# A change to a kernel

A Trainium2 kernel in raw Bass. Each change is traced through the code before it is run; then its result is given, and at the end why.

## The inputs

The reference program's inputs, by name, type and shape:

~~~text
x: float32 [32, 128, 128]
ctx_1024: float32 [32, 77, 128]
mask_BxS2_bk0: bool [32, 77]
L0_attn_qkv_w: float32 [384, 128]
L0_attn_qkv_b: float32 [384]
L0_attn_proj_w: float32 [128, 128]
L0_attn_proj_b: float32 [128]
L0_xattn_rms_scale: float32 [128]
L0_xattn_q_w: float32 [4, 128, 32]
L0_xattn_kv_w: float32 [2, 1, 128, 32]
L0_xattn_out_w: float32 [4, 32, 128]
L0_ffn_clip_x: float32 [1]
L0_ffn_clip_down: float32 [1]
L0_ffn_w_gate: float32 [352, 128]
L0_ffn_w_up: float32 [352, 128]
L0_ffn_w_down: float32 [128, 352]
L1_attn_Wq: float32 [128, 128]
L1_attn_bq: float32 [128]
L1_attn_Wk: float32 [128, 128]
L1_attn_bk: float32 [128]
L1_attn_Wv: float32 [128, 128]
L1_attn_bv: float32 [128]
L1_xattn_ln1_w: float32 [128]
L1_xattn_ln1_b: float32 [128]
L1_xattn_ln2_w: float32 [128]
L1_xattn_ln2_b: float32 [128]
L1_xattn_Wq: float32 [128, 1024]
L1_xattn_Wkv: float32 [128, 2048]
L1_xattn_Wo: float32 [1024, 128]
L1_ffn_attn_mask: bool [512, 512]
L1_ffn_Wg: float32 [128, 16]
L1_ffn_Wq: float32 [16, 128, 64]
L1_ffn_bq: float32 [16, 64]
L1_ffn_Wkv: float32 [16, 128, 128]
L1_ffn_bkv: float32 [16, 128]
L1_ffn_Wo: float32 [16, 64, 128]
L1_ffn_bo: float32 [128]
L1_ffn_ln_g: float32 [128]
L1_ffn_ln_b: float32 [128]
L2_attn_Wq: float32 [128, 128]
L2_attn_Wk: float32 [128, 128]
L2_attn_Wv: float32 [128, 128]
L2_attn_Wo: float32 [128, 128]
L2_attn_bo: float32 [128]
L2_xattn_Wq: float32 [128, 512]
L2_xattn_Wkv: float32 [128, 1024]
L2_xattn_null_kv: float32 [2, 64]
L2_xattn_ln_q_g: float32 [512]
L2_xattn_ln_q_b: float32 [512]
L2_xattn_ln_out_g: float32 [512]
L2_xattn_ln_out_b: float32 [512]
L2_xattn_Wout: float32 [512, 128]
L2_ffn_shared_gate: float32 [256, 128]
L2_ffn_shared_up: float32 [256, 128]
L2_ffn_shared_down: float32 [128, 256]
L2_ffn_gate_w: float32 [8, 128, 256]
L2_ffn_up_w: float32 [8, 128, 256]
L2_ffn_down_w: float32 [8, 256, 128]
L2_ffn_router_w: float32 [8, 128]
L2_ffn_routing_bias: float32 [8]
L3_attn_W_DQ: float32 [128, 32]
L3_attn_b_DQ: float32 [32]
L3_attn_W_UQ: float32 [32, 1024]
L3_attn_b_UQ: float32 [1024]
L3_attn_W_DKV: float32 [128, 32]
L3_attn_b_DKV: float32 [32]
L3_attn_W_UK: float32 [32, 1024]
L3_attn_b_UK: float32 [1024]
L3_attn_W_UV: float32 [32, 1024]
L3_attn_b_UV: float32 [1024]
L3_attn_W_QR: float32 [32, 256]
L3_attn_b_QR: float32 [256]
L3_attn_W_KR: float32 [128, 32]
L3_attn_b_KR: float32 [32]
L3_attn_W_O: float32 [1024, 128]
L3_attn_b_O: float32 [128]
L3_xattn_Wv: float32 [8, 8]
L3_xattn_Wk: float32 [8, 8]
L3_xattn_Wq: float32 [8, 8]
L3_xattn_Wo: float32 [128, 128]
L3_xattn_bo: float32 [128]
L3_ffn_router_w: float32 [8, 128]
L3_ffn_w_gate: float32 [8, 128, 256]
L3_ffn_w_up: float32 [8, 128, 256]
L3_ffn_w_down: float32 [8, 256, 128]
~~~

## The kernel

This version passes the check below. Parts that the changes do not touch are left out, as marked.

~~~python
import numpy as np
from contextlib import ExitStack
import concourse.bass as bass
import concourse.mybir as mybir
F32 = mybir.dt.float32
BF16 = mybir.dt.bfloat16
U8 = mybir.dt.uint8
U32 = mybir.dt.uint32
I32 = mybir.dt.int32
ALU = mybir.AluOpType
ACT = mybir.ActivationFunctionType
AX = mybir.AxisListType
REDUCE_MAX = bass.bass_isa.ReduceOp.max
B, S, D = 32, 128, 128
SC = 77
# ... lines 16 to 19 left out
        self.sem, self.n = scope.semaphore(name), per_step
        scope.signals.append(self)
    def wait(self, eng, t, k):
        eng.wait_ge(self.sem, t * self.n + (k + 1))
    def wait_steps(self, eng, t):
        eng.wait_ge(self.sem, t * self.n + 1)
# ... lines 26 to 29 left out
        self.passed = self.semaphore("waits_passed")
        return self
    def sb(self, name, shape, dt=F32):
        return self.stack.enter_context(self.nc.sbuf_tensor(f"{self.name}_{name}", shape, dt))
    def ps(self, name, shape, dt=F32):
        return self.stack.enter_context(self.nc.psum_tensor(f"{self.name}_{name}", shape, dt))
    def semaphore(self, name):
        sem = self.nc.alloc_semaphore(f"{self.name}_{name}")
        self.sems.append(sem)
        return sem
    def counter(self, name, per_step=1):
        return Signal(self, name, per_step)
    def begin(self):
        for s in self.signals:
            self.nc.gpsimd.sem_inc(s.sem, 1)
        self.signals.clear()
        self.nc.all_engine_barrier()
# ... lines 47 to 51 left out
def settle(eng, passed):
    eng.sem_inc(passed, 1)
# ... lines 54 to 72 left out
        def _(dve):
            dve.wait_ge(made, 4)
            nc.vector.reduce_sum(c["mask8"][:, :], c["head_mask"][:, :, :], axis=AX.X)
    nc.clear_and_free_semaphores([made])
    nc.all_engine_barrier()
def normalize(nc, c, name, src, P, dstT, stages, scale=None, shift=None, token_out=None,
              loads=None):
    G, W = 8, 4
# ... lines 81 to 92 left out
        ps = [sc.ps(f"tp{i}", [128, 512]) for i in range(2)]
# ... lines 94 to 129 left out
            def _(sp):
                if loads:
                    loads["dma"](sp)
# ... lines 133 to 237 left out
def attention(nc, c, name, cfg, load, before):
    with Scope(nc, name) as sc:
        b = load(sc)
        start_loads(sc, b, before)
        H, U, TK = cfg["heads"], cfg["units"], cfg["keys"]
        NB, R = 2, min(4, U)
        LAG = 3
        WLAG = cfg["weigh_lag"]
        HU = H // U
# ... lines 247 to 249 left out
        KC = len(kchunks)
# ... lines 251 to 258 left out
        PT_sb = sc.sb("probs_t", [128, 2, HU, KC, 128])
        OT_sb = sc.sb("heads_out_t", [128, 2, WO // 128, 128])
        Sm = sc.sb("masked_scores", [128, NB, HU, TK]) if masked else None
        S_ps = [sc.ps(f"scores{i}", [128, 512]) for i in range(NB)]
        PT_ps = sc.ps("pt", [128, 512])
        O_ps = [sc.ps(f"o{i}", [128, 512]) for i in range(2)]
        pr_ps = [sc.ps(f"proj{i}", [128, 512]) for i in range(2)]
# ... lines 266 to 271 left out
        scored = sc.counter("scored", U)
        mask_part = sc.counter("mask_part", U)
        maxed = sc.counter("maxed", U)
        exped = sc.counter("exped", U)
        turned = sc.counter("turned", U)
        turned_copied = sc.counter("turned_copied", U)
        weighted = sc.counter("weighted", U)
        inverted = sc.counter("inverted", U)
        divided = sc.counter("divided", U)
        piece_copied = sc.counter("piece_copied", NP)
        out_filled = sc.counter("out_filled")
        biased = sc.counter("biased")
        added = sc.counter("added")
        loaded, nloads = b["loaded"], b["loads"]
# ... lines 286 to 307 left out
        with nc.Block() as block:
# ... lines 309 to 316 left out
                    for dst, src in b["tiles"](t, s):
# ... lines 318 to 342 left out
                    cfg["proj"](b, g, s, pr_ps[g % 2]).then_inc(projected.sem, 1)
# ... lines 344 to 350 left out
                    cfg["scores"](b, u, s, S_ps[u % NB]).then_inc(scored.sem, 1)
# ... lines 352 to 379 left out
                        last = nc.tensor.matmul(out_ps[:, 0:128], OT_sb[:, s, m, :], b["wo"](m),
                                                start=(m == 0), stop=(m == n - 1))
# ... lines 382 to 397 left out
                def before():
                    for g in range(GP):
                        proj(0, 0, g)
                def after():
                    for t, s, u in drain:
                        v = u + WLAG - LAG
                        if v < U:
                            turn(t, v)
                        weigh(t, s, u)
                    output(B - 1, (B - 1) % 2)
                steps(pe, before, slot, after)
            @block.scalar
            def _(act):
# ... lines 411 to 423 left out
                    cfg["copy"](b, g, s, pr_ps[g % 2]).then_inc(proj_copied.sem, 1)
# ... lines 425 to 433 left out
                def copy_piece(t, s, p):
# ... lines 435 to 437 left out
                    nc.scalar.activation(OT_sb[:, s, p * n:p * n + n, :], O_ps[s if NP == 1 else p][:, 0:PW],
                                         ACT.Copy).then_inc(piece_copied.sem, 1)
# ... lines 440 to 454 left out
                def before():
                    for g in range(GP):
                        copy_proj(0, 0, g)
                def after():
                    for old in drain:
                        finish(*old)
                steps(act, before, slot, after)
            @block.vector
            def _(dve):
                if "prepare_dve" in b:
                    b["prepare_dve"](dve)
                def maxima(t, s, u):
                    scored.wait(dve, t, u + 1)
                    if masked:
# ... lines 469 to 474 left out
                        src = Sm[:, u % NB, :, :]
                    else:
                        src = S_ps[u % NB][:, 0:HU * TK].rearrange("p (h k) -> p h k", h=HU)
                    nm = b["columns"](nmax, u) if "columns" in b else nmax[:, u * HU:(u + 1) * HU]
                    nc.vector.tensor_reduce(nm, src, AX.X, ALU.max, negate=True).then_inc(maxed.sem, 1)
                def copy_turned(t, u):
# ... lines 481 to 486 left out
                    else:
                        src = PT_ps[:, :].rearrange("p (h k q) -> p h k q", h=HU, k=KC)
# ... lines 489 to 491 left out
                def divide(t, s, u):
                    exped.wait(dve, t, u + 1)
                    sm = b["columns"](sums[:, s, :], u) if "columns" in b else sums[:, s, u * HU:(u + 1) * HU]
                    nc.vector.reciprocal(rsum[:, u % 2, :], sm).then_inc(inverted.sem, 1)
                    inverted.wait(dve, t, u + 1)
                    nc.vector.tensor_tensor(P_sb[:, u % R, :, :], P_sb[:, u % R, :, :],
                                            rsum[:, u % 2, :].unsqueeze(2).to_broadcast([128, HU, TK]), ALU.mult) \
                        .then_inc(divided.sem, 1)
                def add(t):
                    out_filled.wait(dve, t, 1)
                    if "bo" in b:
                        biased.wait(dve, t, 1)
                    settle(dve, sc.passed)
                    xs = c["x"][:, t, :]
                    nc.vector.tensor_tensor(xs, out_ps[:, 0:128], xs, ALU.add).then_inc(added.sem, 1)
# ... lines 507 to 509 left out
                def slot(t, s, u, first, last):
# ... lines 511 to 517 left out
                    maxima(t, s, u)
                    if post and u == cfg["post_slot"] and not last:
                        do_post(t + 1, 1 - s)
                    if u == U - 1 and not first:
                        add(t - 1)
                def after():
                    for u in (U - 2, U - 1):
                        divide(B - 1, (B - 1) % 2, u)
                    for u in range(U - LAG, U):
                        copy_turned(B - 1, u)
                    add(B - 1)
                steps(dve, (lambda: do_post(0, 0)) if post else (lambda: None), slot, after)
def loader(nc, sc, items, name="loaded"):
    loaded = sc.semaphore(name)
    def dma(sp):
        for dst, src in items:
            sp.dma_start(dst, src, allow_slow_non_contiguous=True).then_inc(loaded, 16)
    return dict(loaded=loaded, loads=len(items), dma=dma)
# ... lines 536 to 610 stand in the diff
    NQK = 128 + SC
    def load(sc):
        wq = sc.sb("wq", [128, 2, 4, 32])
        wk = sc.sb("wk", [128, 2, 4, 32])
        wv = sc.sb("wv", [128, 32])
        wo = sc.sb("wo", [128, 128])
        rms = sc.sb("rms", [128, 2])
        table = sc.sb("rope", [128, 2, NQK])
        cur = sc.sb("tile", [128, 2, NQK])
        raw = sc.sb("raw", [128, 2, NQK])
        turned = sc.sb("rotated", [128, 2, NQK])
        qk = sc.sb("qk_t", [128, 2, NQK])
        v = sc.sb("v", [SC, 2, 32])
# ... lines 624 to 626 left out
        scaled = sc.semaphore("weights_scaled")
        masks = sc.semaphore("masks_ready")
# ... lines 629 to 633 left out
        for half in range(2):
# ... lines 635 to 641 left out
        def prepare_act(act):
            nc.scalar.activation(rms[:, 1:2], rms[:, 0:1], ACT.Copy, bias=1.0).then_inc(scaled, 1)
            act.wait_ge(scaled, 1)
            for w in (wq[:, :, :, :], wk[:, :, :, :], wv[:, :]):
                last = nc.scalar.activation(w, w, ACT.Copy, scale=rms[:, 1:2])
            last.then_inc(scaled, 1)
        def prepare_dve(dve):
            dve.wait_ge(b["loaded"], 16 * b["loads"])
# ... lines 650 to 654 left out
            nc.vector.tensor_tensor(fill[:, :], fill[:, :], keep[:, :], ALU.add).then_inc(masks, 1)
            dve.wait_ge(masks, 3)
        b.update(wq=wq, wk=wk, wv=wv, cur=cur, raw=raw, turned=turned, qk=qk, vb=v, table=table,
                 prepare_act=prepare_act, prepare_dve=prepare_dve, prepared=(scaled, 2),
                 tiles=lambda t, s: [(cur[:, s, 0:128], c["nT"][:, bass.ds(t * 128, 128)]),
                                     (cur[:, s, 128:NQK], c["cT"][:, bass.ds(t * SC, SC)])],
                 mask=lambda t: (MASK_FILL, fill[:, bass.ds(t * SC, SC)]),
                 wo=lambda m: wo[:, :])
        return b
    def proj(b, g, s, bank):
# ... lines 665 to 667 left out
                nc.tensor.matmul(bank[:, o:o + 128], b["wq"][:, i, :, :].rearrange("p n h -> p (n h)"),
                                 b["cur"][:, s, 0:128], start=True, stop=True)
                last = nc.tensor.matmul(bank[:, o + 128:o + NQK], b["wk"][:, i, :, :].rearrange("p n h -> p (n h)"),
                                        b["cur"][:, s, 128:NQK], start=True, stop=True)
            return last
        return nc.tensor.matmul(bank[0:SC, 0:32], b["cur"][:, s, 128:NQK], b["wv"][:, :], start=True, stop=True)
    def copy(b, g, s, bank):
        if g == 0:
            return nc.scalar.activation(b["raw"][:, :, :], bank[:, 0:2 * NQK], ACT.Copy)
        return nc.scalar.activation(b["vb"][:, s, :], bank[0:SC, 0:32], ACT.Copy)
# ... lines 678 to 687 left out
    def scores(b, u, s, bank):
        r = slice(32 * u, 32 * u + 32)
        return nc.tensor.matmul(bank[:, 0:SC], b["qk"][r, s, 0:128], b["qk"][r, s, 128:NQK], start=True, stop=True)
    def weigh(b, h, s, bank, pts):
        return nc.tensor.matmul(bank[32 * h:32 * h + 32, 0:128], b["vb"][:, s, :], pts[0], start=True, stop=True)
# ... lines 693 to 696 left out
def l1_cross_attention(nc, c, T, before):
    H, HD = 16, 64
    NK = SC + 128
    def load(sc):
        wq = sc.sb("wq", [128, 1024])
        wkv = sc.sb("wkv", [128, 2048])
        wo = sc.sb("wo", [128, 8, 128])
        cur = sc.sb("tile", [128, 2, NK])
        q = sc.sb("q_t", [128, 2, 8, 128])
        k = sc.sb("k_t", [128, 2, 8, NK])
# ... lines 707 to 712 left out
        b.update(wq=wq, wkv=wkv, cur=cur, q=q, k=k, vb=v, columns=columns,
                 tiles=lambda t, s: [(cur[:, s, SC:NK], c["nT"][:, bass.ds(t * 128, 128)]),
                                     (cur[:, s, 0:SC], c["cT"][:, bass.ds(t * SC, SC)])],
                 wo=lambda m: wo[:, m, :])
# ... lines 717 to 721 left out
                last = nc.tensor.matmul(bank[:, m * 128:(m + 1) * 128], b["wq"][:, n * 128:(n + 1) * 128],
                                        b["cur"][:, s, SC:NK], start=True, stop=True)
# ... lines 724 to 741 left out
        part, half = (g - 6) // 2, (g - 6) % 2
        p = (SC, 128)[part]
        return nc.scalar.activation(b["vb"][0:p, s, part, half * 512:half * 512 + 512], bank[0:p, :], ACT.Copy)
    def scores(b, u, s, bank):
        r = slice(64 * (u % 2), 64 * (u % 2) + 64)
        for j in range(2):
            m = 2 * (u // 2) + j
            last = nc.tensor.matmul(bank[:, j * NK:(j + 1) * NK], b["q"][r, s, m, :], b["k"][r, s, m, :],
                                    start=True, stop=True)
        return last
    def weigh(b, h, s, bank, pts):
        r, m = 64 * (h % 2), h // 2 % 4
        for kc in range(2):
            last = nc.tensor.matmul(bank[r:r + 64, m * 128:(m + 1) * 128],
                                    b["vb"][0:(SC, 128)[kc], s, kc, h * HD:(h + 1) * HD], pts[kc],
                                    start=(kc == 0), stop=(kc == 1))
        return last
# ... lines 759 to 764 left out
def l3_attention(nc, c, T, before):
    H, DK, DC = 8, 128, 32
    DB = DC + 1
    KR = 64
    scale = float(DK + DC) ** -0.5
    with Scope(nc, "l3_prep") as pre:
# ... lines 771 to 777 left out
        filled, loaded = pre.semaphore("filled"), pre.semaphore("loaded")
        with Scope(nc, "l3_fold") as sc:
            ups = sc.sb("w_up", [DB, 3, H * DK])
            turned_w = sc.sb("w_up_t", [128, 3, H, DB])
            wo = sc.sb("wo", [128, H, 128])
            bo = sc.sb("bo", [1, 128])
            bias_row = sc.sb("bias_row", [1, 128])
            turned, copied, folded = (sc.semaphore(n) for n in ("turned", "copied", "folded"))
# ... lines 786 to 803 left out
            def dma(sp):
                sp.wait_ge(filled, 3)
                for dst, src in items:
                    sp.dma_start(dst, src, allow_slow_non_contiguous=True).then_inc(loaded, 16)
# ... lines 808 to 811 left out
            with nc.Block() as block:
                @block.tensor
                def _(pe):
                    pe.wait_ge(loaded, 16 * len(items))
# ... lines 816 to 831 left out
                    nc.tensor.matmul(b_ps[0:1, 0:128], c["ones"][0:1, 0:1], bo[:, :], start=False, stop=True) \
                        .then_inc(folded, 1)
                    pe.wait_ge(copied, 4)
                    nc.tensor.matmul(b_ps[:, 128:256], c["ones"][0:1, :], bias_row[:, :], start=True, stop=True) \
# ... lines 836 to 848 left out
        def load(sc):
            cur = sc.sb("tile", [128, 2, 128])
            cq = sc.sb("compressed_q", [DB, 128])
            kk = sc.sb("keys", [KR + 32, 2, 128])
            qq = sc.sb("queries", [KR + 32, 2, H, 128])
            v = sc.sb("values", [128, 2, DC])
            return dict(loaded=loaded, loads=len(items), dma=lambda sp: None, cur=cur, cq=cq, kk=kk, qq=qq, vb=v,
                        tiles=lambda t, s: [(cur[:, s, :], c["nT"][:, bass.ds(t * 128, 128)])],
                        wo=lambda m: wg[:, m, :], bo=bg[:, :])
        def proj(b, g, s, bank):
            if g == 0:
                nc.tensor.matmul(bank[0:DB, 0:128], wdq[:, :], b["cur"][:, s, :], start=True, stop=True)
                return nc.tensor.matmul(bank[0:KR + 32, 128:256], wdk[:, :], b["cur"][:, s, :], start=True, stop=True)
# ... lines 862 to 867 left out
        def copy(b, g, s, bank):
# ... lines 869 to 871 left out
            if g < 3:
                h = 4 * (g - 1)
                return nc.scalar.activation(b["qq"][:, s, h:h + 4, :], bank[0:KR + 32, :], ACT.Copy, scale=scale)
            return nc.scalar.activation(b["vb"][:, s, :], bank[:, 0:DC], ACT.Copy)
        def scores(b, u, s, bank):
            for j in range(2):
                last = nc.tensor.matmul(bank[:, j * 128:(j + 1) * 128], b["qq"][:, s, 2 * u + j, :], b["kk"][:, s, :],
                                        start=True, stop=True)
            return last
        def weigh(b, h, s, bank, pts):
            r = 32 * (h % 4)
            return nc.tensor.matmul(bank[r:r + 32, (h // 4) * 128:(h // 4 + 1) * 128], b["vb"][:, s, :], pts[0],
                                    start=True, stop=True)
        attention(nc, c, "l3_attn", dict(weigh_lag=3, heads=H, units=4, v_groups=(3,), keys=128, dv=DC, proj_groups=4, weigh=weigh,
                                         schedule=[[("p", 0)], [("p", 1)], [("p", 2)], [("p", 3), ("o", 0)]],
                                         key_chunks=[(0, 128)], proj=proj, copy=copy, scores=scores, first_feeds=True,
                                         unit_heads=lambda u: [2 * u + j for j in range(2)]), load,
                  lambda b: None)
def l3_cross_attention(nc, c, T, before):
    H, HD = 16, 8
    def load(sc):
# ... lines 893 to 902 stand in the diff
        items = [(wo[:, :], T["L3_xattn_Wo"]), (bo[:, :], row(T["L3_xattn_bo"]).to_broadcast([128, 128]))]
        for i, n in enumerate(("Wq", "Wk", "Wv")):
# ... lines 905 to 911 stand in the diff
                                    pattern=[[-HD, H]], channel_multiplier=1).then_inc(mask_made, 1)
            pool.wait_ge(mask_made, 2)
            nc.gpsimd.affine_select(out=diag[:, :], in_=diag[:, :], compare_op=ALU.is_ge, fill=0.0, base=HD - 1,
                                    pattern=[[HD, H]], channel_multiplier=-1).then_inc(mask_made, 1)
        def prepare_dve(dve):
            dve.wait_ge(mask_made, 3)
            dve.wait_ge(b["loaded"], 16 * b["loads"])
            for i in range(3):
                last = nc.vector.tensor_tensor(w[:, i, :].rearrange("p (h d) -> p h d", h=H),
# ... lines 921 to 954 stand in the diff
        count[0] += 1
        ins.then_inc(part, 1)
        dve.wait_ge(part, count[0])
    def bc(ap):
        return ap.unsqueeze(2).to_broadcast([128, n, m])
    src = val
    for r in range(2):
        then(nc.vector.tensor_reduce(w["top"][:, r, 0:n], src, AX.X, ALU.max))
        then(nc.vector.tensor_tensor(w["eq"], src, bc(w["top"][:, r, 0:n]), ALU.is_equal))
        then(nc.vector.tensor_scalar(w["eq"], w["eq"], -float(m), float(m), ALU.mult, ALU.add))
        then(nc.vector.tensor_tensor(w["eq"], w["eq"], first_of, ALU.add))
        then(nc.vector.tensor_reduce(w["index"][:, r, 0:n], w["eq"], AX.X, ALU.min))
        then(nc.vector.tensor_tensor(w["hot"][r], first_of, bc(w["index"][:, r, 0:n]), ALU.is_equal))
        if r == 0:
            then(nc.vector.tensor_scalar(w["rest"], w["hot"][0], -1.0e38, None, ALU.mult))
            then(nc.vector.tensor_tensor(w["rest"], w["rest"], val, ALU.add))
            src = w["rest"]
    return then
def route_and_mix(nc, c, T, name, E, sigmoid_first, router, bias, experts, before):
    shared = len(experts) > 1
    NE = E + (1 if shared else 0)
    G, N = 4, B // 4
    with Scope(nc, name) as sc:
# ... lines 978 to 981 left out
        cur = sc.sb("tiles", [128, 2, 512])
# ... lines 983 to 995 left out
        start_loads(sc, dict(dma=dma), before)
        with Scope(nc, name + "_route") as rt:
# ... lines 998 to 1000 left out
            w = dict(top=rt.sb("top", [128, 2, B]), index=rt.sb("top_index", [128, 2, B]),
                     eq=rt.sb("eq", [128, B, E])[:, :, :], rest=rt.sb("rest", [128, B, E])[:, :, :],
                     hot=[rt.sb(f"hot{i}", [128, B, E])[:, :, :] for i in range(2)])
# ... lines 1004 to 1008 left out
            index_made, values_ready, top_part, gates_ready, sig_done = (
                rt.semaphore(n) for n in ("index_made", "values_ready", "top_part", "gates_ready", "sig_done"))
            rt.begin()
            with nc.Block() as block:
                @block.gpsimd
                def _(pool):
                    nc.gpsimd.iota(iota_i[:, :, :], pattern=[[0, B], [1, E]], base=0, channel_multiplier=0) \
                        .then_inc(index_made, 1)
                @block.tensor
                def _(pe):
                    pe.wait_ge(rl["loaded"], 16 * rl["loads"])
# ... lines 1020 to 1029 left out
                                    last = nc.tensor.matmul(o, c["ones"][0:1, :], rb[:, :], start=False, stop=True)
                            last.then_inc(routed[s].sem, 1)
                @block.scalar
                def _(act):
                    with act.Fori(0, N // 2) as it:
                        routed[1].wait_steps(act, it)
                        settle(act, rt.passed)
                        nc.scalar.activation(cur[:, 1, :], c["nT"][:, bass.ds((it * 2 + 1) * 512, 512)],
                                             ACT.Copy).then_inc(tile_ready[1].sem, 1)
# ... lines 1039 to 1043 left out
                    if not sigmoid_first:
                        act.wait_ge(gates_ready, 1)
                        nc.scalar.activation(gates[:, :, :], w["top"][:, :, :], ACT.Sigmoid).then_inc(sig_done, 1)
# ... lines 1047 to 1054 left out
                        nc.vector.tensor_copy(cur[:, 0, :], c["nT"][:, bass.ds(it * 1024, 512)]) \
# ... lines 1056 to 1086 left out
        weighted = sc.counter("weighted", NE)
        added = sc.counter("added", NE)
# ... lines 1089 to 1093 left out
        def steps(eng, body, last):
            body(0, 0, True)
            with eng.Fori(0, (N - 2) // 2) as it:
                for s in range(2):
                    body(it * 2 + 1 + s, (1 + s) % 2, False)
            body(N - 1, (N - 1) % 2, False)
            last(N - 1, (N - 1) % 2)
# ... lines 1101 to 1108 left out
                    nc.gpsimd.tensor_copy(cur[:, s, :], c["nT"][:, bass.ds(t * 512, 512)]).then_inc(tile_ready.sem, 1)
# ... lines 1110 to 1155 left out
            def _(act):
                def body(t, s, first):
                    for n in range(2 * NE):
                        hidden_done.wait(act, t, n + 1)
                        two_back(h_done, act, t, n)
                        nc.scalar.activation(SG[:, n % 2, :], gu[n % 2][0][:, :], ACT.Silu).then_inc(silu_done.sem, 1)
                steps(act, body, lambda t, s: None)
# ... lines 1163 to 1195 left out
    scale = float(D) ** -0.5
    with Scope(nc, "l1_attn") as sc:
        w = sc.sb("w", [128, 3, 128])
        bq = sc.sb("bq", [128, 1])
        bk = sc.sb("bk", [128, 1])
        bv = sc.sb("bv", [1, 128])
        bq_s = sc.sb("bq_scaled", [128, 1])
        causal = sc.sb("causal", [128, 128])
        cur = sc.sb("tiles", [128, 2, 512])
        q = sc.sb("q_t", [128, 2, 512])
        k = sc.sb("k_t", [128, 2, 512])
        v = sc.sb("v", [128, 2, G, 128])
        Sm = sc.sb("masked", [128, 2, G, 128])
        P = sc.sb("probs", [128, 2, G, 128])
# ... lines 1210 to 1217 left out
        s_ps, o_ps = sc.ps("s_ps", [128, 512]), sc.ps("o_ps", [128, 512])
        names = ("tile_ready", "qk_done", "v_done", "qk_copied", "scored", "masked", "maxed", "exped", "inverted",
                 "v_scaled", "out_done", "added")
        tile_ready, qk_done, v_done, qk_copied, scored, masked_, maxed, exped, inverted, v_scaled, out_done, added = (
            sc.counter(n) for n in names)
# ... lines 1223 to 1238 left out
                    nc.gpsimd.tensor_copy(cur[:, s, :], c["nT"][:, bass.ds(t * 512, 512)]).then_inc(tile_ready.sem, 1)
# ... lines 1240 to 1316 left out
def l2_attention(nc, c, T, before):
    G, N, H = 4, B // 4, 16
# ... lines 1319 to 1469 left out
def l2_cross_attention(nc, c, T, before):
    H, HD, I = 8, 64, 512
    NK = SC + 1
# ... lines 1473 to 1751 left out
def l0_ffn(nc, c, T, before):
    QMAX, MAGIC = 127.0, 12582912.0
    I = 352
# ... lines 1755 to 1791 left out
            def _(pool):
                pool.wait_ge(scaled, 1)
                nc.gpsimd.partition_all_reduce(amax[:, 0:1], mx[:, 0:1], 128, REDUCE_MAX) \
                    .then_inc(all_max, 1)
            @block.scalar
            def _(act):
                act.wait_ge(b["loaded"], 16 * b["loads"])
                nc.scalar.activation(clip[:, :], clip[:, :], ACT.Sigmoid).then_inc(clipped, 1)
# ... lines 1800 to 1915 left out
            def _(pool):
                pool.wait_ge(scaled, 3)
                nc.gpsimd.partition_all_reduce(amax[:, 1:2], mx[:, 0:1], 128, REDUCE_MAX) \
                    .then_inc(all_max, 1)
# ... lines 1920 to 2050 left out
                def _(sp):
                    sp.dma_start(rows.rearrange("(p s) d -> p s d", s=B), tok[:, :, :]).then_inc(stored, 16)
                    sp.wait_ge(stored, 16)
                @block.gpsimd
                def _(pool):
                    nc.gpsimd.iota(iota_i[:, :, :], pattern=[[0, E], [1, B]], base=0, channel_multiplier=0)
                    nc.gpsimd.iota(base_i[:, :], pattern=[[0, 1]], base=0, channel_multiplier=B).then_inc(index_made, 1)
# ... lines 2058 to 2121 left out
                def _(pool):
                    for e in range(E):
                        for k in range(CAP):
                            nc.gpsimd.indirect_dma_start(
                                out=hg[:, e, k, :], out_offset=None, in_=rows,
                                in_offset=bass.IndirectOffsetOnAxis(ap=idx[:, e, k:k + 1], axis=0)).then_inc(gathered[e // GE], 16)
# ... lines 2128 to 2200 left out
                def _(pe):
                    pe.wait_ge(summed, 4)
                    nc.tensor.transpose(s_ps[:, :], att[:, :, :].rearrange("p n e -> p (n e)"), c["ident"][:, :]) \
                        .then_inc(turned, 1)
                    pe.wait_ge(part, 4)
                    nc.tensor.transpose(p_ps[:, :], pt[:, :], c["ident"][0:64, 0:64]).then_inc(back, 1)
                @block.scalar
                def _(act):
                    act.wait_ge(part, 2)
                    nc.scalar.activation(pt[:, :], s_ps[:, :], ACT.Exp, bias=nm[:, 0:1], scale=scale,
                                         accum_out=ssum[:, 0:1]).then_inc(exped, 1)
# ... lines 2212 to 2252 left out
                def _(sp):
                    sp.wait_ge(scattered, 16 * E * CAP)
                    sp.dma_start(tok[:, :, :], rows.rearrange("(p s) d -> p s d", s=B)).then_inc(fetched, 16)
                    sp.wait_ge(fetched, 16)
# ... lines 2257 to 2328 left out
                def _(dve):
                    gain_and_add(dve, nc.vector, part[0], slice(0, 22))
                @block.gpsimd
                def _(pool):
                    gain_and_add(pool, nc.gpsimd, part[1], slice(22, B))
def program(nc, T, out, stop):
    with ExitStack() as keep:
        def sb(name, shape, dt=F32):
            return keep.enter_context(nc.sbuf_tensor(name, shape, dt))
# ... lines 2338 to 2345 left out
            def _(sp):
                sp.dma_start(c["x"][:, :, :], T["x"].rearrange("b s d -> s b d")).then_inc(inputs_in, 16)
                sp.dma_start(c["ctx"][:, :, :], T["ctx_1024"].rearrange("b s d -> s b d")).then_inc(inputs_in, 16)
                sp.wait_ge(inputs_in, 32)
# ... lines 2350 to 2365 left out
                    def _(sp):
                        b["dma"](sp)
                        sp.wait_ge(b["loaded"], 16 * b["loads"])
# ... lines 2369 to 2394 left out
            def _(sp):
                sp.dma_start(out.rearrange("b s d -> s b d"), c["x"][:, :, :]).then_inc(stored, 16)
                sp.wait_ge(stored, 16)
# ... lines 2398 to 2430 left out
~~~

## The check

Each version is built for the chip and then run in the instruction-level simulator with its race detector on. The run must end, and the outputs must be finite and agree with the reference within bounds. A version can fail by a data race, a semaphore race, a deadlock, NaN or inf, wrong values, a read of memory that it has not written, or a refusal by the build. The simulator fills memory that was never written with NaN and refuses most reads of bytes that still belong to an earlier tile.

## Change 1, to the kernel above

~~~diff
--- before.py
+++ after.py
@@ -536,75 +536,328 @@
 def start_loads(sc, b, before):
     sc.begin()
     before(b)
-def spread_values(nc, v, s, src, keys):
-    for j in range(4):
-        last = nc.scalar.activation(v[0:keys, s, :, j, 8 * j:8 * j + 8],
-                                    src.rearrange("p (u j d) -> p u j d", j=4, d=8)[:, :, j, :], ACT.Copy)
-    return last
-def weigh_small(nc, b, h, s, bank, pts):
-    u, j = h // 4, h % 4
-    return nc.tensor.matmul(bank[32 * u:32 * u + 32, 0:128], b["vb"][:, s, u, j, :], pts[0],
-                            start=(j == 0), stop=(j == 3))
+def row(ap):
+    return ap.rearrange("(a p) -> a p", a=1)
+def column(ap):
+    return ap.rearrange("(p a) -> p a", a=1)
+def narrow_heads(nc, c, name, TK, scale, load, before):
+    J = 4
+    with Scope(nc, name) as sc:
+        b = load(sc)
+        loaded, nloads = b["loaded"], b["loads"]
+        cur = sc.sb("keys_pair", [128, 2, 2 * TK])
+        q = sc.sb("q_t", [128, 4, 128])
+        km = sc.sb("k_t", [128, 2, J, 2 * TK])
+        v = sc.sb("v", [128, 16, 160])
+        own_one = sc.sb("own_one", [128, J, 32])
+        own_row = sc.sb("own_row", [128, 32])
+        pick = sc.sb("minus_own", [128, J, TK])
+        top = sc.sb("top", [128, 2, 4, 32])
+        top_t = sc.sb("top_t", [128, 2, 128])
+        P = sc.sb("probs_t", [TK, 2, 4, J, 128])
+        rden = sc.sb("inverse_sums", [128, 2, 128])
+        OT = sc.sb("heads_out_t", [128, 2, 128])
+        zeroed = sc.semaphore("zeroed")
+        own_summed = sc.semaphore("own_summed")
+        picked = sc.semaphore("picked")
+        first_pool = b.get("prepare_pool")
+        def prepare_pool(pool):
+            nc.gpsimd.memset(v[:, :, :], 0.0)
+            nc.gpsimd.memset(top[:, :, :, :], 0.0)
+            nc.gpsimd.memset(own_one[:, :, :], 0.0).then_inc(zeroed, 1)
+            pool.wait_ge(zeroed, 1)
+            for j in range(J):
+                last = nc.gpsimd.memset(own_one[:, j, 8 * j:8 * j + 8], 1.0)
+            last.then_inc(zeroed, 1)
+            if first_pool:
+                first_pool(pool)
+        b["prepare_pool"] = prepare_pool
+        start_loads(sc, b, before)
+        S_ps = sc.ps("scores", [128, 2, 512])
+        ST_ps = sc.ps("scores_t", [128, 4, 512])
+        pr_ps = sc.ps("proj", [128, 512])
+        o_ps = sc.ps("o", [128, 512])
+        o_at, den_at = o_ps[:, 0:128], o_ps[:, 128:256]
+        top_at, out_at = S_ps[:, 0, 0:128], S_ps[:, 1, 0:128]
+        pair_ready = sc.counter("pair_ready")
+        qk_projected = sc.counter("qk_projected")
+        v_projected = sc.counter("v_projected")
+        q_copied = sc.counter("q_copied")
+        k_copied = sc.counter("k_copied")
+        v_copied = sc.counter("v_copied")
+        scored = sc.counter("scored", 2)
+        maxed = sc.counter("maxed", 2)
+        top_turned = sc.counter("top_turned")
+        top_copied = sc.counter("top_copied")
+        t_scored = sc.counter("t_scored")
+        exped = sc.counter("exped")
+        weighted = sc.counter("weighted")
+        inverted = sc.counter("inverted")
+        divided = sc.counter("divided")
+        out_filled = sc.counter("out_filled")
+        biased = sc.counter("biased")
+        added = sc.counter("added")
+        def has(t, n):
+            return not isinstance(t, int) or 0 <= t + n < B
+        def steps(eng, before, slot, after):
+            before()
+            for i in range(4):
+                slot(i, i, i // 2)
+            with eng.Fori(1, B // 4 - 1) as it:
+                for i in range(4):
+                    slot(it * 4 + i, i, it * 2 + i // 2)
+            for i in range(4):
+                slot(B - 4 + i, i, B // 2 - 2 + i // 2)
+            after()
+        sc.begin()
+        with nc.Block() as block:
+            @block.gpsimd
+            def _(pool):
+                pool.wait_ge(loaded, 16 * nloads)
+                def pair_copy(g, s):
+                    v_projected.wait_steps(pool, g - 1 if not isinstance(g, int) else max(g - 1, 0))
+                    settle(pool, sc.passed)
+                    nc.gpsimd.tensor_copy(cur[:, s, :], b["keys"](g)).then_inc(pair_ready.sem, 1)
+                def slot(t, i, g):
+                    if i % 2 == 0 and has(t, 2):
+                        pair_copy(g + 1, 1 - i // 2)
+                    settle(pool, sc.passed)
+                    nc.gpsimd.tensor_tensor(c["x"][:, t, :], c["x"][:, t, :], b["bo"], ALU.add).then_inc(biased.sem, 1)
+                steps(pool, lambda: pair_copy(0, 0), slot, lambda: None)
+            @block.tensor
+            def _(pe):
+                pe.wait_ge(loaded, 16 * nloads)
+                pe.wait_ge(picked, 1)
+                if "prepared" in b:
+                    pe.wait_ge(b["prepared"][0], b["prepared"][1])
+                def project_qk(g, s):
+                    pair_ready.wait(pe, g, 1)
+                    v_copied.wait_steps(pe, g)
+                    settle(pe, sc.passed)
+                    nc.tensor.matmul(pr_ps[:, 0:256], b["wq"], b["queries"](g), start=True, stop=True)
+                    nc.tensor.matmul(pr_ps[:, 256:256 + 2 * TK], b["wk"], cur[:, s, :], start=True, stop=True) \
+                        .then_inc(qk_projected.sem, 1)
+                def project_v(g, s):
+                    k_copied.wait(pe, g, 1)
+                    settle(pe, sc.passed)
+                    for a in range(2):
+                        last = nc.tensor.matmul(pr_ps[0:TK, a * 128:a * 128 + 128], cur[:, s, a * TK:(a + 1) * TK],
+                                                b["wv"], start=True, stop=True)
+                    last.then_inc(v_projected.sem, 1)
+                def scores(t, i, g, half):
+                    if half == 0:
+                        k_copied.wait(pe, g, 1)
+                        top_copied.wait_steps(pe, t)
+                        added.wait_steps(pe, t - 2 if not isinstance(t, int) else max(t - 2, 0))
+                    else:
+                        maxed.wait(pe, t, 1)
+                    settle(pe, sc.passed)
+                    for a in range(2):
+                        r = slice(64 * half + 32 * a, 64 * half + 32 * a + 32)
+                        last = nc.tensor.matmul(S_ps[:, a, 0:J * TK], q[r, i, :],
+                                                km[r, i // 2, :, i % 2 * TK:i % 2 * TK + TK], start=True, stop=True)
+                    last.then_inc(scored.sem, 1)
+                def turn(t, s):
+                    maxed.wait(pe, t, 2)
+                    settle(pe, sc.passed)
+                    nc.tensor.transpose(top_at, top[:, s, :, :].rearrange("p u r -> p (u r)"), c["ident"][:, :]) \
+                        .then_inc(top_turned.sem, 1)
+                def scores_t(t, i):
+                    top_copied.wait(pe, t, 1)
+                    exped.wait_steps(pe, t)
+                    settle(pe, sc.passed)
+                    for j in range(J):
+                        for u in range(4):
+                            r = slice(32 * u, 32 * u + 32)
+                            nc.tensor.matmul(ST_ps[0:TK, u, j * 128:j * 128 + 128], km[r, i // 2, j, i % 2 * TK:i % 2 * TK + TK], q[r, i, :],
+                                             start=True, stop=False)
+                        for u in range(4):
+                            r = slice(32 * u, 32 * u + 32)
+                            last = nc.tensor.matmul(ST_ps[0:TK, u, j * 128:j * 128 + 128], pick[r, j, :],
+                                                    top_t[r, i % 2, :], start=False, stop=True)
+                    last.then_inc(t_scored.sem, 1)
+                def weigh(t, i, g, half):
+                    if half == 0:
+                        exped.wait(pe, t, 1)
+                        v_copied.wait(pe, g, 1)
+                        divided.wait_steps(pe, t)
+                    settle(pe, sc.passed)
+                    for j in range(J):
+                        for u in range(4):
+                            own = own_one[0:TK, j, :] if half else v[0:TK, 4 * i + u, 32 * j:32 * j + 32]
+                            last = nc.tensor.matmul((o_at, den_at)[half][32 * u:32 * u + 32, :], own,
+                                                    P[:, i % 2, u, j, :], start=(j == 0), stop=(j == 3))
+                    if half == 1:
+                        last.then_inc(weighted.sem, 1)
+                def output(t, s):
+                    divided.wait(pe, t, 1)
+                    settle(pe, sc.passed)
+                    nc.tensor.matmul(out_at, OT[:, s, :], b["wo"], start=True, stop=True).then_inc(out_filled.sem, 1)
+                def slot(t, i, g):
+                    for half in range(2):
+                        if has(t, 1):
+                            scores(t + 1, (i + 1) % 4, g + i % 2, half)
+                        if has(t, -1):
+                            weigh(t - 1, (i - 1) % 4, g - 1 + i % 2, half)
+                    if has(t, 1):
+                        turn(t + 1, 1 - i % 2)
+                    if has(t, -2):
+                        output(t - 2, i % 2)
+                    if has(t, 2 - i % 2):
+                        if i % 2 == 0:
+                            project_qk(g + 1, 1 - i // 2)
+                        else:
+                            project_v(g + 1, 1 - i // 2)
+                    if has(t, 1):
+                        scores_t(t + 1, (i + 1) % 4)
+                def before():
+                    project_qk(0, 0)
+                    project_v(0, 0)
+                    for half in range(2):
+                        scores(0, 0, 0, half)
+                    turn(0, 0)
+                    scores_t(0, 0)
+                def after():
+                    for half in range(2):
+                        weigh(B - 1, 3, B // 2 - 1, half)
+                    output(B - 2, 0)
+                    added.wait_steps(pe, B - 1)
+                    output(B - 1, 1)
+                steps(pe, before, slot, after)
+            @block.scalar
+            def _(act):
+                act.wait_ge(loaded, 16 * nloads)
+                def q_copy(g, s, t):
+                    qk_projected.wait(act, g, 1)
+                    t_scored.wait_steps(act, t)
+                    settle(act, sc.passed)
+                    dst = q[:, 2 * s:2 * s + 2, :].rearrange("p a k -> p (a k)")
+                    if "bq" in b:
+                        i = nc.scalar.activation(dst, pr_ps[:, 0:256], ACT.Identity, bias=b["bq"])
+                    else:
+                        i = nc.scalar.activation(dst, pr_ps[:, 0:256], ACT.Copy)
+                    i.then_inc(q_copied.sem, 1)
+                def exps(t, s):
+                    t_scored.wait(act, t, 1)
+                    if not isinstance(t, int) or t >= 2:
+                        weighted.wait(act, t - 2, 1)
+                    settle(act, sc.passed)
+                    nc.scalar.activation(P[:, s, :, :, :].rearrange("p u j k -> p u (j k)"), ST_ps[0:TK, :, :], ACT.Exp,
+                                         scale=scale).then_inc(exped.sem, 1)
+                def slot(t, i, g):
+                    exps(t, i % 2)
+                    if i % 2 == 0 and has(t, 2):
+                        q_copy(g + 1, 1 - i // 2, t)
+                steps(act, lambda: q_copy(0, 0, 0), slot, lambda: None)
+            @block.vector
+            def _(dve):
+                if "prepare_dve" in b:
+                    b["prepare_dve"](dve)
+                dve.wait_ge(loaded, 16 * nloads)
+                dve.wait_ge(zeroed, 2)
+                nc.vector.reduce_sum(own_row[:, :], c["ident"][:, :].rearrange("p (u r) -> p r u", r=32), axis=AX.X) \
+                    .then_inc(own_summed, 1)
+                dve.wait_ge(own_summed, 1)
+                nc.vector.tensor_scalar(pick[:, :, :], own_row[:, 0:J].unsqueeze(2).to_broadcast([128, J, TK]), -1.0, None,
+                                        ALU.mult).then_inc(picked, 1)
+                def k_copy(g, s, t):
+                    q_copied.wait(dve, g, 1)
+                    t_scored.wait_steps(dve, t)
+                    settle(dve, sc.passed)
+                    own = c["mask8"][:, :].unsqueeze(2).to_broadcast([128, J, 2 * TK])
+                    src = pr_ps[:, 256:256 + 2 * TK].unsqueeze(1).to_broadcast([128, J, 2 * TK])
+                    dst = km[:, s, :, :]
+                    if "bk" in b:
+                        i = nc.vector.scalar_tensor_tensor(out=dst, in0=src, scalar=b["bk"], in1=own, op0=ALU.add,
+                                                           op1=ALU.mult)
+                    else:
+                        i = nc.vector.tensor_tensor(dst, src, own, ALU.mult)
+                    i.then_inc(k_copied.sem, 1)
+                def v_copy(g, s, t):
+                    v_projected.wait(dve, g, 1)
+                    if not isinstance(t, int) or t >= 2:
+                        weighted.wait(dve, t - 2, 1)
+                    settle(dve, sc.passed)
+                    dst = v[0:TK, 8 * s:8 * s + 8, :].rearrange("p a (j x) -> p a j x", x=40)[:, :, :, 0:8]
+                    src = pr_ps[0:TK, 0:256].rearrange("p (a j d) -> p a j d", j=J, d=8)
+                    if "bv" in b:
+                        i = nc.vector.tensor_tensor(dst, src, b["bv"].rearrange("p (a j d) -> p a j d", j=J, d=8),
+                                                    ALU.add)
+                    else:
+                        i = nc.vector.tensor_copy(dst, src)
+                    i.then_inc(v_copied.sem, 1)
+                def maxima(t, s, half):
+                    scored.wait(dve, t, half + 1)
+                    if half == 0 and (not isinstance(t, int) or t >= 2):
+                        top_turned.wait(dve, t - 2, 1)
+                    settle(dve, sc.passed)
+                    nc.vector.tensor_reduce(top[:, s, 2 * half:2 * half + 2, 0:J],
+                                            S_ps[:, :, 0:J * TK].rearrange("p a (j k) -> p a j k", j=J), AX.X, ALU.max) \
+                        .then_inc(maxed.sem, 1)
+                def top_copy(t, s):
+                    top_turned.wait(dve, t, 1)
+                    if not isinstance(t, int) or t >= 2:
+                        t_scored.wait(dve, t - 2, 1)
+                    settle(dve, sc.passed)
+                    nc.vector.tensor_copy(top_t[:, s, :], top_at).then_inc(top_copied.sem, 1)
+                def divide(t, s):
+                    weighted.wait(dve, t, 1)
+                    settle(dve, sc.passed)
+                    nc.vector.reciprocal(rden[:, s, :], den_at).then_inc(inverted.sem, 1)
+                    inverted.wait(dve, t, 1)
+                    if not isinstance(t, int) or t >= 2:
+                        out_filled.wait(dve, t - 2, 1)
+                    settle(dve, sc.passed)
+                    nc.vector.tensor_tensor(OT[:, s, :], o_at, rden[:, s, :], ALU.mult).then_inc(divided.sem, 1)
+                def add(t):
+                    out_filled.wait(dve, t, 1)
+                    biased.wait(dve, t, 1)
+                    settle(dve, sc.passed)
+                    xs = c["x"][:, t, :]
+                    nc.vector.tensor_tensor(xs, out_at, xs, ALU.add).then_inc(added.sem, 1)
+                def slot(t, i, g):
+                    if has(t, 1):
+                        for half in range(2):
+                            maxima(t + 1, 1 - i % 2, half)
+                        top_copy(t + 1, 1 - i % 2)
+                    if has(t, -2):
+                        add(t - 2)
+                    if has(t, -1):
+                        divide(t - 1, 1 - i % 2)
+                    if has(t, 2 - i % 2):
+                        if i % 2 == 0:
+                            k_copy(g + 1, 1 - i // 2, t)
+                        else:
+                            v_copy(g + 1, 1 - i // 2, t)
+                def before():
+                    k_copy(0, 0, 0)
+                    v_copy(0, 0, 0)
+                    for half in range(2):
+                        maxima(0, 0, half)
+                    top_copy(0, 0)
+                def after():
+                    divide(B - 1, 1)
+                    for t in (B - 2, B - 1):
+                        add(t)
+                steps(dve, before, slot, after)
 def l0_attention(nc, c, T, before):
-    H, HD = 16, 8
-    scale = float(HD) ** -0.5
     def load(sc):
         w = sc.sb("wqkv", [128, 384])
         wo = sc.sb("wo", [128, 128])
         bqk = sc.sb("bqk", [128, 2])
-        bv = sc.sb("bv", [1, 128])
+        bv = sc.sb("bv", [128, 2, 128])
         bo = sc.sb("bo", [128, 128])
-        bq_s = sc.sb("bq_scaled", [128, 1])
-        bk_m = sc.sb("bk_masked", [128, 4])
-        cur = sc.sb("tile", [128, 2, 128])
-        q = sc.sb("q_t", [128, 2, 128])
-        km = sc.sb("k_t", [128, 2, 4, 128])
-        v = sc.sb("v", [128, 2, 4, 4, 32])
-        zeroed = sc.semaphore("zeroed")
-        biases = sc.semaphore("biases_ready")
         qb = T["L0_attn_qkv_b"]
         b = loader(nc, sc, [(w[:, :], T["L0_attn_qkv_w"]), (wo[:, :], T["L0_attn_proj_w"]),
                             (bqk[:, :], qb[0:256].rearrange("(a p) -> p a", p=128)),
-                            (bv[:, :], qb[256:384].rearrange("(a p) -> a p", a=1)),
-                            (bo[:, :], T["L0_attn_proj_b"].rearrange("(a p) -> a p", a=1).to_broadcast([128, 128]))])
-        def prepare_act(act):
-            nc.scalar.activation(bq_s[:, :], bqk[:, 0:1], ACT.Copy, scale=scale)
-            nc.scalar.activation(bk_m[:, :], c["mask8"][:, :], ACT.Copy, scale=bqk[:, 1:2]).then_inc(biases, 1)
-            act.wait_ge(biases, 1)
-            act.wait_ge(zeroed, 1)
-        b.update(w=w, bq=bq_s, bk=bk_m, bv=bv, cur=cur, q=q, km=km, vb=v, prepare_act=prepare_act,
-                 tiles=lambda t, s: [(cur[:, s, :], c["nT"][:, bass.ds(t * 128, 128)])],
-                 prepare_pool=lambda pool: nc.gpsimd.memset(v[:, :, :, :, :], 0.0).then_inc(zeroed, 1),
-                 wo=lambda m: wo[:, :], bo=bo[:, :])
+                            (bv[:, 0, :], row(qb[256:384]).to_broadcast([128, 128])),
+                            (bv[:, 1, :], row(qb[256:384]).to_broadcast([128, 128])),
+                            (bo[:, :], row(T["L0_attn_proj_b"]).to_broadcast([128, 128]))])
+        b.update(wq=w[:, 0:128], wk=w[:, 128:256], wv=w[:, 256:384], wo=wo[:, :], bo=bo[:, :],
+                 bq=bqk[:, 0:1], bk=bqk[:, 1:2], bv=bv[:, :, :].rearrange("p a e -> p (a e)"),
+                 queries=lambda g: c["nT"][:, bass.ds(g * 256, 256)], keys=lambda g: c["nT"][:, bass.ds(g * 256, 256)])
         return b
-    def proj(b, g, s, bank):
-        t = b["cur"][:, s, :]
-        if g == 0:
-            for i in range(2):
-                last = nc.tensor.matmul(bank[:, i * 128:(i + 1) * 128], b["w"][:, i * 128:(i + 1) * 128], t,
-                                        start=True, stop=True)
-            return last
-        nc.tensor.matmul(bank[:, 0:128], t, b["w"][:, 256:384], start=True, stop=False)
-        return nc.tensor.matmul(bank[:, 0:128], c["ones"][0:1, :], b["bv"][:, :], start=False, stop=True)
-    def copy(b, g, s, bank):
-        if g == 0:
-            nc.scalar.activation(b["q"][:, s, :], bank[:, 0:128], ACT.Identity, bias=b["bq"][:, 0:1], scale=scale)
-            for j in range(4):
-                last = nc.scalar.activation(b["km"][:, s, j, :], bank[:, 128:256], ACT.Identity,
-                                            bias=b["bk"][:, j:j + 1], scale=c["mask8"][:, j:j + 1])
-            return last
-        return spread_values(nc, b["vb"], s, bank[:, 0:128], 128)
-    def scores(b, u, s, bank):
-        r = slice(32 * u, 32 * u + 32)
-        return nc.tensor.matmul(bank[:, :], b["q"][r, s, :], b["km"][r, s, :, :].rearrange("p j k -> p (j k)"),
-                                start=True, stop=True)
-    attention(nc, c, "l0_attn", dict(weigh_lag=3, heads=H, units=4, v_groups=(1,), schedule=[[("p", 0)], [], [], [("p", 1), ("o", 0)]], keys=128, dv=HD, proj_groups=2, weigh=lambda *a: weigh_small(nc, *a),
-                                     key_chunks=[(0, 128)], proj=proj, copy=copy, scores=scores,
-                                     unit_heads=lambda u: [4 * u + j for j in range(4)]), load, before)
-def row(ap):
-    return ap.rearrange("(a p) -> a p", a=1)
-def column(ap):
-    return ap.rearrange("(p a) -> p a", a=1)
+    narrow_heads(nc, c, "l0_attn", 128, 8.0 ** -0.5, load, before)
 def l0_cross_attention(nc, c, T, before):
     H, HD = 4, 32
     MASK_FILL, UNBOUNDED = -2.3819763e+38, 3.4028234e+38
@@ -893,10 +1146,6 @@
         w = sc.sb("w_heads", [128, 3, 128])
         wo = sc.sb("wo", [128, 128])
         bo = sc.sb("bo", [128, 128])
-        cur = sc.sb("tile", [128, 2, 128 + SC])
-        q = sc.sb("q_t", [128, 2, 128])
-        km = sc.sb("k_t", [128, 2, 4, SC])
-        v = sc.sb("v", [SC, 2, 4, 4, 32])
         w8 = sc.sb("w_rows", [128, 3, HD])
         diag = sc.sb("own_columns", [128, H])
         mask_made, spread = sc.semaphore("mask_made"), sc.semaphore("weights_spread")
@@ -905,7 +1154,6 @@
             items.append((w8[:, i, :], T["L3_xattn_" + n].unsqueeze(0).to_broadcast([H, HD, HD])))
         b = loader(nc, sc, items)
         def prepare_pool(pool):
-            nc.gpsimd.memset(v[:, :, :, :, :], 0.0)
             nc.gpsimd.memset(diag[:, :], 1.0).then_inc(mask_made, 1)
             pool.wait_ge(mask_made, 1)
             nc.gpsimd.affine_select(out=diag[:, :], in_=diag[:, :], compare_op=ALU.is_ge, fill=0.0, base=0,
@@ -921,34 +1169,11 @@
                                                w8[:, i, :].unsqueeze(1).to_broadcast([128, H, HD]),
                                                diag[:, :].unsqueeze(2).to_broadcast([128, H, HD]), ALU.mult)
             last.then_inc(spread, 1)
-        b.update(w=w, cur=cur, q=q, km=km, vb=v, prepare_pool=prepare_pool, prepare_dve=prepare_dve,
-                 prepared=(spread, 1),
-                 tiles=lambda t, s: [(cur[:, s, 0:128], c["nT"][:, bass.ds(t * 128, 128)]),
-                                     (cur[:, s, 128:128 + SC], c["cT"][:, bass.ds(t * SC, SC)])],
-                 wo=lambda m: wo[:, :], bo=bo[:, :])
+        b.update(wq=w[:, 0, :], wk=w[:, 1, :], wv=w[:, 2, :], wo=wo[:, :], bo=bo[:, :], prepare_pool=prepare_pool,
+                 prepare_dve=prepare_dve, prepared=(spread, 1),
+                 queries=lambda g: c["nT"][:, bass.ds(g * 256, 256)], keys=lambda g: c["cT"][:, bass.ds(g * 2 * SC, 2 * SC)])
         return b
-    def proj(b, g, s, bank):
-        tq, tk = b["cur"][:, s, 0:128], b["cur"][:, s, 128:128 + SC]
-        if g == 0:
-            nc.tensor.matmul(bank[:, 0:128], b["w"][:, 0, :], tq, start=True, stop=True)
-            return nc.tensor.matmul(bank[:, 128:128 + SC], b["w"][:, 1, :], tk, start=True, stop=True)
-        return nc.tensor.matmul(bank[0:SC, 0:128], tk, b["w"][:, 2, :], start=True, stop=True)
-    def copy(b, g, s, bank):
-        if g == 0:
-            nc.scalar.activation(b["q"][:, s, :], bank[:, 0:128], ACT.Copy, scale=float(D) ** -0.5)
-            for j in range(4):
-                last = nc.scalar.activation(b["km"][:, s, j, :], bank[:, 128:128 + SC], ACT.Copy,
-                                            scale=c["mask8"][:, j:j + 1])
-            return last
-        return spread_values(nc, b["vb"], s, bank[0:SC, 0:128], SC)
-    def scores(b, u, s, bank):
-        r = slice(32 * u, 32 * u + 32)
-        return nc.tensor.matmul(bank[:, 0:4 * SC], b["q"][r, s, :], b["km"][r, s, :, :].rearrange("p j k -> p (j k)"),
-                                start=True, stop=True)
-    attention(nc, c, "l3_xattn", dict(weigh_lag=3, heads=H, units=4, v_groups=(1,), schedule=[[("p", 0)], [], [], [("p", 1), ("o", 0)]],
-                                       keys=SC, dv=HD, proj_groups=2, weigh=lambda *a: weigh_small(nc, *a),
-                                      key_chunks=[(0, SC)], proj=proj, copy=copy, scores=scores,
-                                      unit_heads=lambda u: [4 * u + j for j in range(4)]), load, before)
+    narrow_heads(nc, c, "l3_xattn", SC, float(D) ** -0.5, load, before)
 def top_two(nc, dve, sc, w, val, n, m, first_of, part):
     count = [0]
     def then(ins):
~~~

### Trace

1. Diff order. (a) `spread_values` and `weigh_small` go. `row` and `column` move up. (b) New `narrow_heads` brings SBUF `cur`, `q`, `km`, `v`, `own_one`, `own_row`, `pick`, `top`, `top_t`, `P`, `rden`, `OT`. PSUM: `S_ps` (2 banks), `ST_ps` (4), `pr_ps` (1), `o_ps` (1). It adds seventeen counters, plus `zeroed`, `own_summed`, `picked`. (c) `l0_attention` is rewired onto it with TK=128, and `bv` grows to [128,2,128]. (d) `l3_cross_attention` is rewired with TK=SC=77, its own `cur`/`q`/`km`/`v` and the v memset removed.

2. PSUM space: 2+4+1+1 = 8 banks, exactly the 8 of 2 KiB per partition. They are allocated after `start_loads(sc, b, before)`. Whether `before` has released its banks by then depends on its Scope closing, which the `with Scope` form suggests. The largest SBUF items are `P` at 16384 B, `v` at 10240 B and `km` at 8192 B. No full total is formed.

3. Who calls `prepare_pool`? `dve.wait_ge(zeroed, 2)` needs it, and the new Pool block does not call it. It is set in `b` before `start_loads`, so the caller would be inside `before`. Those lines are left out, so nothing is concluded from this.

4. Is the `v` layout right? The copy puts head part j at column 40j..40j+8 of a 160-wide row. `weigh` takes columns 32j..32j+32, so the values sit at offset 8j inside it. The row index is 8s+4(i%2)+u = 4i+u for s=i//2. Reader and writer agree, and the remaining columns are zero from the memset.

5. Accumulation bits. In `weigh`, quadrant u of `o_ps` starts at j=0 and finishes at j=3 for half 0 before half 1 starts in the same bank, so no group is open when bits are cleared. In `scores_t`, bank u opens at part j, receives its `pick` matmul, and then part j+1 opens. No partial sum is lost. The Trainium skill's PSUM page says a start clears bits over bank × quadrant and leaves data, which is what both rely on.

6. Row tiles. `ST_ps` bank u is only written from row group u. `S_ps` bank a is written by row groups a (half 0) and a+2 (half 1), with `maxed.wait(pe, t, 1)` between. Since that maximum waits for `scored`, the two tiles are not in flight together.

7. Semaphore arithmetic. `begin` gives every signal one increment. `wait(t, 1)` for a one-per-step signal is `>= t + 2`, that is t+1 real increments, so event t is done. `wait_steps(t)` is `>= t + 1`, that is t real increments, so events 0..t-1 are done. The counters are created after `start_loads`, so only the second `sc.begin()` primes them, once.

8. PE prologue: `project_qk(0,0)` waits for pair_ready ≥ 2, given by `pair_copy(0, 0)`. Then `q_copy(0)`, `k_copy(0)`, `project_v(0)` and `v_copy(0)` follow in turn. `scores(0)` waits top_copied ≥ 1 and added ≥ 1, both primed. `turn(0)` waits maxed for both halves, and `scores_t(0)` waits top_copied ≥ 2. DVE's `before` supplies all of these in that order.

9. Slot 0 on PE: `scores(1)` waits added ≥ max(-1,0)+1 = 1, met. `turn(1)`, then `project_qk(1, 1)` after pair_ready ≥ 3 from Pool's slot 0. `scores_t(1)` waits exped ≥ 2, given by ACT's `exps(0)`. Met.

10. Slot 1 on PE: `scores(2)` needs k_copied ≥ 3, and DVE's slot 0 issues `k_copy(1)` after `top_copy(1)`. The added threshold is max(0,0)+1 = 1, met. `weigh(0)` has exped ≥ 2 and v_copied ≥ 2. `turn(2)`, then no output since `has(1,-2)` is false, then `project_v(1)` and `scores_t(2)`. DVE runs `maxima(2)`, `top_copy(2)`, `divide(0)` and `v_copy(1)`. All advance.

11. Slot 2 on PE. The first call is `scores(3, 3, 1, 0)`. Its line `added.wait_steps(pe, t - 2 if not isinstance(t, int) else max(t - 2, 0))` has t=3, so wait_steps(1), added ≥ 2. That is one real increment, `add(0)`. Who performs it? DVE's `add(0)` begins with `out_filled.wait(dve, 0, 1)`, out_filled ≥ 2, which only `output(0)` raises.

12. Where is `output(0)` issued? `if has(t, -2): output(t - 2, i % 2)` is first true at t=2, and stands after both `scores` halves and the turn of that same slot. Neither `before` nor slots 0 and 1 call it. PE therefore waits at `scores(3)` for an increment that depends on its own later instruction. A PE sequencer does not pass a blocked wait; the Trainium skill's Tensor Engine page limits reordering to LDWEIGHTS pull-ahead, and matmuls stay in program order.

13. Could DVE get there by another road? In slot 2 DVE first runs `maxima(3)`, which waits scored for step 3, itself not issued. So `add(0)` is also behind PE's `scores(3)` on DVE's queue. The cycle closes twice, and Pool's `biased` has no part in it.

14. General check that the bound is not misread. Bank 1 is last filled before `scores(t')` by `output(t'-4)` of the previous slot, so the reuse hazard needs adds through t'-4, wait_steps(t'-3). The line asks for adds through t'-3, one more than has been issued. The loop trips repeat it with `t - 2` on register values, but slot 2 of the peeled first four is already stuck.

15. Remaining places, briefly. `exps` guards P with weighted of t-2, and `divide` guards `OT` with out_filled of t-2. `top_copy` guards `top_t` with t_scored of t-2. `q_copy` into slots 2s..2s+1 happens after t_scored of the preceding use. Each DVE operation has at most one PSUM tensor, and Pool touches SBUF only. ACT's four-bank read of `ST_ps` covers bytes fully written by four j parts. No earlier fault appears in slots 0 and 1.

16. Weighing. The circular wait at slot 2 of `l0_attn` is independent of timing, given one priming increment per signal, which `begin` prints. The caller of `prepare_pool` is unseen, but its absence would also end in a stall. The forecast is a hang, met in the first use of `narrow_heads`.

Verdict before the run: it deadlocks (chance of passing: 4 in 100).

### Result

The version deadlocked.

~~~text
DeadlockException: Deadlock detected!
simulate(): machine quiescent with 5 timeline(s) still parked — deadlock:
  Core 0: PE waits for DVE, DVE waits for PE.
  The program has branches, so an instruction said to be still to come may never run.
  Core 0: PE is stuck at I-814 (EventSemaphore, just before kernel.py:657): l0_attn_added (Sem122) is 1 and must be >= 2. DVE I-1958 (TensorTensor, kernel.py:817) would add 1, but comes 7 instructions after I-1946, where DVE is stuck; 11 more instructions would add to it.
  Core 0: DVE is stuck at I-1946 (EventSemaphore, just before kernel.py:794): l0_attn_scored (Sem111) is 7 and must be >= 8. PE I-816 (Matmult, kernel.py:657) would add 1, but comes 2 instructions after I-814, where PE is stuck; 17 more instructions would add to it.
  Core 0: SP is stuck at I-2289 (EventSemaphore): barrier_Pool_Activation_PE_DVE_SP_release (Sem97) is 0 and must be >= 1. PL I-2292 (EventSemaphore, just before kernel.py:51) would add 4, but comes 24 instructions after I-567, where PL is stuck; 86 more instructions would add to it.
  Core 0: ACT is stuck at I-1813 (EventSemaphore, just before kernel.py:736): l0_attn_qk_projected (Sem106) is 3 and must be >= 4. PE I-868 (Matmult, kernel.py:638) would add 1, but comes 47 instructions after I-814, where PE is stuck; 3 more instructions would add to it.
  ... the rest is left out
~~~

## Trying a fix

Steps 11, 12 and 14 found it. PE at I-814 wants `l0_attn_added` ≥ 2 for `scores(3)`; DVE at I-1946 wants `l0_attn_scored` ≥ 8, which I-816 supplies. A repair must ask only for adds through t-4, hence `wait_steps` of t-3. No other printed wait has this slip.

~~~diff
--- before.py
+++ after.py
@@ -649,5 +649,5 @@
                         k_copied.wait(pe, g, 1)
                         top_copied.wait_steps(pe, t)
-                        added.wait_steps(pe, t - 2 if not isinstance(t, int) else max(t - 2, 0))
+                        added.wait_steps(pe, t - 3 if not isinstance(t, int) else max(t - 3, 0))
                     else:
                         maxed.wait(pe, t, 1)
~~~

`scores(3)` now needs only the primed 1, and `scores(4)` needs `add(0)`, whose `output(0)` stands in slot 2. The last output before `scores(t)` is `output(t-4)`, so bank 1 of `S_ps` stays guarded. In the last slots `divided` orders the outputs behind earlier adds on DVE. The remaining risk is a fault hidden later: the `Fori` trips, the tail, or the first run of `l3_xattn` with 77 keys, none reached before. Chance of passing: 84 in 100.

The patched version passed the check.

The run confirms that the wait in `scores` was the fault and that both narrow blocks, the loop trips and the tail run under the check; the patched version was not run on a chip. The patch cures the fault. PE still waits for the add that last read bank 1, so the guard stays, no order is added and nothing of the change is given up. No other printed wait needs mending.

## Why change 1 failed

A wait must not ask for an event that depends, directly or through another engine, on an instruction that comes after the wait on its own queue. The rule follows from the in-order wait on PE and from `output` standing behind `scores` in `slot`.

Before the change the printed `scores` lines wrote `S_ps` while the output matmul wrote `out_ps`, a separate name whose allocation is left out. The change placed `out_at` inside `S_ps`, which made a wait on `added` necessary, but only for the adds through t-4. A chip would hang too (not run): the hang page lists unsatisfiable semaphore waits as a cause.

The trace in hindsight. The forecast before the run was right. Steps 11 to 13 decided it, and step 14 derived the bound that the patched version uses.

One count is false, without effect. Step 1 says "seventeen counters", but from `pair_ready` to `added` the code makes eighteen.

Steps 2 and 3 rested on left-out lines. Step 3's doubt over `prepare_pool` is settled: PE passed `pe.wait_ge(picked, 1)`, which DVE raises only after `dve.wait_ge(zeroed, 2)`. Step 2's doubt over space is settled too, since the patched version built and passed with the same allocations.

To carry over. When a software-pipelined loop guards a reused buffer with a step-offset wait, count which event that wait needs, from the first slots on, and follow what that event depends on through the other engines. Nothing on that path may stand behind the wait on the waiting queue.
